# A change to a kernel

A Trainium2 kernel in raw Bass. Each change is traced through the code before it is run; then its result is given, and at the end why.

## The inputs

From the reference program:

~~~python
kernel_name = 'mk_conv_attn_hybrid_d2_conv_nchw768_r4_b6fe8a'
~~~

The reference program's inputs, by name, type and shape:

~~~text
x: float32 [4, 192, 16, 16]
L0_conv_w1: float32 [2, 8, 24, 24]
L0_conv_b1: float32 [2, 8, 24]
L0_conv_w2: float32 [2, 8, 24, 24]
L0_conv_b2: float32 [2, 8, 24]
L1_attn_w_qkv: float32 [192, 576]
L1_attn_b_qkv: float32 [576]
L1_attn_w_proj: float32 [192, 192]
L1_attn_b_proj: float32 [192]
L1_ffn_w_gate: float32 [192, 16]
L1_ffn_expert_bias: float32 [16]
L1_ffn_wg: float32 [16, 192, 384]
L1_ffn_wu: float32 [16, 192, 384]
L1_ffn_wd: float32 [16, 384, 192]
L1_ffn_swg: float32 [192, 384]
L1_ffn_swu: float32 [192, 384]
L1_ffn_swd: float32 [384, 192]
~~~

## The kernel

This version passes the check below. Parts that the changes do not touch are left out, as marked.

~~~python
from contextlib import ExitStack
import numpy as np
import concourse.bass as bass
from concourse import mybir
F32 = mybir.dt.float32
BF16 = mybir.dt.bfloat16
F16 = mybir.dt.float16
F32R = mybir.dt.float32r
I32 = mybir.dt.int32
U32 = mybir.dt.uint32
ALU = mybir.AluOpType
ACT = mybir.ActivationFunctionType
AX = mybir.AxisListType
B, C, H, W = 4, 192, 16, 16
N = H * W
TOK = B * N
NT = TOK // 128
CH = C // 2
WF = W // 2 + 1
MODES = H * WF
MA = 80
# ... lines 22 to 27 left out
HEADS, HD = 12, 16
QUAD = 4
QUADS = HEADS // QUAD
UNITS = 2 * QUADS
LEAD = 3
SPAN = B * UNITS
SCALE = HD ** -0.5
# ... lines 35 to 42 left out
assert 2 * TILES >= HALVES_MAX and 2 * TILES <= 64
assert SURE % 2 == 0 and TILES % 2 == 1
# ... lines 45 to 51 stand in the diff
assert BEFORE * GU <= E * GU - SPECTRAL
# ... lines 53 to 60 stand in the diff
    h, w = np.meshgrid(np.arange(H), np.arange(W), indexing="ij")
    k1, k2 = np.meshgrid(np.arange(H), np.arange(WF), indexing="ij")
    turn = (np.outer(h.ravel(), k1.ravel()) % H) / H + (np.outer(w.ravel(), k2.ravel()) % W) / W
    angle = 2 * np.pi * turn
    forward = np.concatenate([np.cos(angle), -np.sin(angle)], 1) / np.sqrt(N)
    twice = np.where((k2.ravel() == 0) | (k2.ravel() == W // 2), 1.0, 2.0)[:, None]
    real, imag = twice * np.cos(angle).T / np.sqrt(N), -twice * np.sin(angle).T / np.sqrt(N)
    order = np.arange(N).reshape(N // 4, 4).T.ravel()
    inverse = np.zeros((128, 3, N))
# ... lines 70 to 72 left out
    f = np.concatenate([
        forward.reshape(2, 128, 2 * MODES).transpose(1, 0, 2).reshape(128, -1),
        inverse.reshape(128, -1),
        np.eye(128),
        np.tile(np.arange(128), (128, 1)),
# ... lines 78 to 83 stand in the diff
    g = np.concatenate([before, np.ones((128, 128)), upto[:, :E]], 1)
    return f, g.astype(mybir.dt.np(BF16))
F_FWD = 0
F_INV = F_FWD + 2 * 2 * MODES
F_IDENT = F_INV + 3 * N
F_IOTA = F_IDENT + 128
# ... lines 90 to 96 stand in the diff
        def sb(name, shape, dt=F32):
            return ctx.enter_context(nc.sbuf_tensor(name, shape, dt))
# ... lines 99 to 102 left out
        cf = sb("cf", [128, F_ALL - F_IDENT])
        cb = sb("cb", [128, 256 + E], BF16)
        table = lambda start, end: cf[:, start - F_IDENT:end - F_IDENT]
        ident = table(F_IDENT, F_IOTA)
# ... lines 107 to 125 stand in the diff
        clipped = carve(2 * 2 * C).rearrange("p (s c) -> p s c", s=2)
        y_low = carve(B * 2 * C).rearrange("p (b q r c) -> p b q r c", b=B, q=GROUPS, r=2)
        y_high = carve(B * C).rearrange("p (b c) -> p b c", b=B)
        w2 = carve(GROUPS * 2 * GC).rearrange("p (q r o) -> p q r o", q=GROUPS, r=2)
        assert at[0] <= (E - LATE) * GU
# ... lines 131 to 136 left out
        assert at[0] == E * GU
        wgate = sb("wgate", [128, 2, E])
        carve(0, E * GU + 4 * (GU + DN) + 4 * TILE - 40 * N)
        assert at[0] >= (E - LATE) * GU
        qk_sb = carve(2 * QUADS * 2 * N).rearrange("p (s m n) -> p s m n", s=2 * QUADS, m=2)
        q_shifted = carve(QUADS * N).rearrange("p (s n) -> p s n", s=QUADS)
        negmax = carve(QUADS * 2 * 128).rearrange("p (s q f) -> p s q f", s=QUADS, q=2)
        v_sb = carve(2 * 2 * HEADS * 32).rearrange("p (s k h d) -> p s k h d", s=2, k=2, h=HEADS)
# ... lines 145 to 158 stand in the diff
        std = carve(NT)
# ... lines 160 to 170 stand in the diff
        xhat2 = carve(NT * C).rearrange("p (t c) -> p t c", t=NT)
        assert at[0] <= after_xT
        carve(0, after_xT)
        hid_s = carve(FC * 512).rearrange("p (f n) -> p f n", f=FC)
        silu_s = [carve(512) for _ in range(2)]
# ... lines 176 to 181 left out
        temporary = at[0]
# ... lines 183 to 206 left out
        xg = carve(2 * C, x_base + B * 2 * N).rearrange("p (s c) -> p s c", s=2)
# ... lines 208 to 210 left out
        assert at[0] <= after_xT
# ... lines 212 to 215 left out
        assert at[0] <= x_base
        y_back = carve(NT * TOPK * C, 0).rearrange("p (t k c) -> p t k c", t=NT, k=TOPK)
        out_T = carve(B * 2 * N).rearrange("p (b k n) -> p b k n", b=B, k=2)
# ... lines 219 to 221 left out
        bank = [grid[:, i, :] for i in range(QUAD)] + [ctx.enter_context(nc.psum_tensor(f"bank{i}", [128, 512], F32)) for i in range(QUAD, 8)]
        names = """ld_fwd ld_const ld_w1 ld_w2 ld_res ld_attn ld_qkv ld_shared ld_experts ld_late
# ... lines 224 to 230 stand in the diff
        padded_ready ended_ready is_part_ready is_tile_ready id_tile_ready expert_ready used_ready loop_act loop_dve pair_ready slot_pair_ready scattered slot_token_ready
        sg_done su_done silu_s_ready hid_s_ready shared_done shared_ready
        xg_done xgT_ready w_gu_ready w_gu_first w_dn_ready gate_up_done silu_ready hidden_ready hT_done hT_ready down_done y_out_ready
        mixed half_mixed outT_done outT_ready stored""".split()
        S = {n: sem(n) for n in names}
# ... lines 236 to 256 left out
        def max_banks(n):
            i = 0 if n == 0 else 2
            return slice(i, i + 2)
# ... lines 260 to 267 stand in the diff
                    yield bank[(3 * pair + b % 2) % 4][0:MA, 0:2 * C], y_low[0:MA, b].rearrange("p q r c -> p (q r c)")
# ... lines 269 to 272 left out
        def load_blocks(queue, dst, src, sem):
            for k in range(2):
                i, o = slice(BLK * k, BLK * k + BLK), slice(BLK * k, BLK * k + BLK)
                im = slice(IM + BLK * k, IM + BLK * k + BLK)
                block_k = src.rearrange("r (q k) i o -> k r i q o", k=2)[k]
                for r in range(2):
                    queue.dma_start(dst[i, :, r, o], block_k[r]).then_inc(sem, 16)
                    queue.dma_start(dst[im, :, 1 - r, o], block_k[r]).then_inc(sem, 16)
        @block.sync
        def _(sp):
            sp.dma_start(fwd, a["tables_f32"][:, F_FWD:F_INV].rearrange("p (k m) -> p k m", k=2)).then_inc(S["ld_fwd"], 16)
            for b in (1, 3):
                load_pixels(sp, b)
            sp.wait_ge(S["zeroed"], 3)
            load_blocks(sp, w2, a["w2"], S["ld_w2"])
            sp.dma_start(w2[GC:GC + 1, :, :, :], a["b2"].rearrange("r n o -> r (n o)").rearrange("r (q c) -> q r c", c=GC).unsqueeze(0)).then_inc(S["ld_w2"], 16)
            sp.dma_start(inv, a["tables_f32"][:, F_INV:F_IDENT].rearrange("p (k n) -> p k n", k=3)).then_inc(S["ld_const"], 16)
            sp.dma_start(cf[:, :], a["tables_f32"][:, F_IDENT:]).then_inc(S["ld_const"], 16)
# ... lines 291 to 301 stand in the diff
            sp.dma_start(bproj[:, :], a["b_proj"].partition_broadcast(128)).then_inc(S["ld_attn"], 16)
            sp.dma_start(wgate[0:CH, :, :], a["w_gate"].rearrange("(k p) n -> p k n", k=2)).then_inc(S["ld_attn"], 16)
            sp.dma_start(wgate[CH:CH + 1, 1, :], a["expert_bias"].unsqueeze(0)).then_inc(S["ld_attn"], 16)
            sg = shared_gu[0:CH, :].rearrange("p (k f) -> p k f", k=2)
            sp.dma_start(sg[:, :, 0:FF], a["swg"].rearrange("(k p) f -> p k f", k=2)).then_inc(S["ld_shared"], 16)
            sp.dma_start(sg[:, :, FF:], a["swu"].rearrange("(k p) f -> p k f", k=2)).then_inc(S["ld_shared"], 16)
            sp.dma_start(shared_dn[:, :].rearrange("p (k c) -> p k c", k=FC),
                         a["swd"].rearrange("(k p) c -> p k c", k=FC)).then_inc(S["ld_shared"], 16)
            def load_expert(e, sem):
                sp.dma_start(gu_e(e)[:, 0:FF], a["wg"][e][0:128, :]).then_inc(sem, 16)
                sp.dma_start(gu_e(e)[:, FF:2 * FF], a["wu"][e][C - 128:C, :]).then_inc(sem, 16)
                sp.dma_start(gu_e(e)[64:128, 2 * FF:], a["wg"][e][128:C, :]).then_inc(sem, 16)
                sp.dma_start(gu_e(e)[0:64, 2 * FF:], a["wu"][e][0:C - 128, :]).then_inc(sem, 16)
            for e in range(BEFORE):
                load_expert(e, S["ld_experts"])
            for e in range(E):
                sp.dma_start(dn_e(e).rearrange("p (k c) -> p k c", k=FC), a["wd"][e].rearrange("(k p) c -> p k c", k=FC)).then_inc(S["ld_experts"], 16)
            sp.wait_ge(S["tok_ready"], B)
            for e in range(BEFORE, E - LATE):
                load_expert(e, S["ld_late"])
            sp.wait_ge(S["st_done"], UNITS * B)
            for e in range(E - LATE, E):
                load_expert(e, S["ld_late"])
            sp.wait_ge(S["scattered"], 1)
            for t in range(NT):
                sp.dma_start(y_back[:, t].rearrange("p k c -> p (k c)"),
                             pair_rows[TOPK * TILE * t:TOPK * TILE * (t + 1), :].rearrange("(p k) c -> p (k c)", k=TOPK)).then_inc(back[t], 16)
            for b in range(B):
                sp.wait_ge(S["outT_ready"], b + 1)
                sp.dma_start(out[b].rearrange("(k p) h w -> p k (h w)", k=2), out_T[0:CH, b]).then_inc(S["stored"], 16)
            sp.wait_ge(S["stored"], 16 * B)
        @block.gpsimd
        def _(pool):
# ... lines 335 to 337 left out
            nc.gpsimd.memset(pix[:, :, 2 * C:], 0.0).then_inc(S["zeroed"], 1)
# ... lines 339 to 358 stand in the diff
            pool.wait_ge(S["is_tile_ready"], 1)
            nc.gpsimd.tensor_tensor(id_tile, is_tile, pair_id.unsqueeze(2).broadcast_to([128, NT * TOPK, 32]), ALU.mult).then_inc(S["id_tile_ready"], 1)
# ... lines 361 to 402 left out
        def _(act):
# ... lines 404 to 407 left out
            with nc.allow_non_contiguous_dma(reason="a bias per channel"):
                for r in range(2):
                    act.dma_start(b1[IM * r:IM * r + GC, :], a["b1"][r].rearrange("n o -> (n o)").rearrange("(q p) -> p q", p=GC)).then_inc(S["ld_w1"], 16)
            for b in range(B):
                act.wait_ge(S["spec_done"], 2 * b + 1)
                act.activation(spec[:, 0:2, b * MODES:(b + 1) * MODES],
                               bank[2 * b][:, 0:2 * MODES].rearrange("p (q m) -> p q m", q=2), ACT.Copy).then_inc(S["spec_act"], 1)
            act.wait_ge(S["ld_w1"], 10 * 16)
            for v in range(2 * GROUPS):
                bp, q = v // GROUPS, v % GROUPS
                act.wait_ge(S["hid_done"], v + 1)
                act.activation(hid[:, q, bp * 2 * MODES:(bp + 1) * 2 * MODES],
                               bank[4 + v % 4][:, 0:2 * MODES], ACT.Relu, bias=b1[:, q:q + 1]).then_inc(S["hid_ready"], 1)
            act.wait_ge(S["eps_set"], 1)
            act.activation(warm, eps_col, ACT.Sqrt)
            def token_major(s):
                pair, h = s // 2, s % 2
                act.wait_ge(S["tok_done"], s + 1)
                dst = tok[:, 4 * pair + h:4 * pair + h + 3:2, :].rearrange("p b (g i) -> p b g i", i=3)
                src = bank[s][:, 0:3 * 128].rearrange("p (i b g) -> p b g i", i=3, b=2)
                act.activation(dst, src, ACT.Copy).then_inc(S["tok_ready"], 1)
            def deviations(tiles, mv, std_sem):
                act.wait_ge(S[mv], tiles.stop)
# ... lines 431 to 442 stand in the diff
                act.wait_ge(S["v_done"], b + 1)
                if b >= 2:
                    act.wait_ge(S["pv_done"], QUADS * (b - 1))
                act.activation(v_sb[:, b % 2, :, :, 0:HD],
                               bank[7][:, 0:2 * C].rearrange("p (k h d) -> p k h d", k=2, d=HD), ACT.Copy).then_inc(S["v_ready"], 1)
            def tokens_for_experts(b):
                act.wait_ge(S["x2T_done"], b + 1)
                act.activation(x2T[0:CH, b, :, :], x2T_bank(b)[0:CH, :].rearrange("p (k n) -> p k n", k=2), ACT.Copy).then_inc(S["x2T_ready"], 1)
# ... lines 451 to 460 left out
            for s in range(2, 4):
# ... lines 462 to 467 stand in the diff
                xT_rows(b)
            queries_keys(2)
            values(0)
            for n in range(SPAN):
# ... lines 472 to 476 left out
                if n % 2 and (n + 5) // 2 < B * QUADS:
# ... lines 478 to 490 left out
            def columns(t, p):
# ... lines 492 to 494 left out
                act.activation(xgT[:, p], bank[5][:, 0:256].rearrange("p (k n) -> p k n", k=2), ACT.Copy).then_inc(S["xgT_ready"], 1)
            def expert(t, h):
                return act.value_load(expert_i[0:1, bass.ds(2 * t + h, 1)], min_val=0, max_val=E - 1)
            def down_weights(t, p):
                if not (isinstance(t, int) and t < 2):
                    act.wait_ge(S["down_done"], t - 1)
                for h in range(2):
                    act.activation(w_dn[:, p, h, :], dn_e(expert(t, h)), ACT.Copy).then_inc(S["w_dn_ready"], 1)
# ... lines 503 to 507 left out
            def hidden_columns(t):
# ... lines 509 to 511 left out
                act.activation(hiddenT, bank[4][:, 0:FF], ACT.Copy).then_inc(S["hT_ready"], 1)
# ... lines 513 to 525 left out
            act.activation(w_gu[:, 0, 1, :], gu_e(expert(0, 1)), ACT.Copy).then_inc(S["w_gu_first"], 1)
# ... lines 527 to 536 left out
            act.activation(ended_act, eps_col, ACT.Copy).then_inc(S["loop_act"], 1)
            for u in range(FC + 1, 2 * FC):
                shared_silu(u)
            for b in range(B):
                act.wait_ge(S["outT_done"], b + 1)
                act.activation(out_T[0:CH, b, :, :], bank[b][0:CH, :].rearrange("p (k n) -> p k n", k=2), ACT.Copy).then_inc(S["outT_ready"], 1)
        @block.vector
        def _(dve):
            vec = nc.vector
            vec.memset(eps_col, EPS).then_inc(S["eps_set"], 1)
            for b in range(B):
                dve.wait_ge(S["spec_done"], 2 * b + 2)
                vec.tensor_copy(spec[:, 2:4, b * MODES:(b + 1) * MODES],
                                bank[2 * b + 1][:, 0:2 * MODES].rearrange("p (q m) -> p q m", q=2)).then_inc(S["spec_dve"], 1)
                if b == 1:
# ... lines 552 to 569 stand in the diff
                dve.wait_ge(S["img_done"], z + 1)
                vec.tensor_tensor(img[:, pair, 384 * jj:384 * jj + 384], bank[4 + z][:, 0:384],
                                  x_res[:, pair, 384 * jj:384 * jj + 384], ALU.add).then_inc(S["img_ready"], 1)
# ... lines 573 to 579 left out
            def normal(tiles, dst, part, sem_std, sem_rstd, sem_out):
                dve.wait_ge(S[sem_std], part + 1)
                vec.reciprocal(rstd[:, tiles.start:tiles.stop], std[:, tiles.start:tiles.stop]).then_inc(S[sem_rstd], 1)
                dve.wait_ge(S[sem_rstd], part + 1)
# ... lines 584 to 589 stand in the diff
                    dve.wait_ge(S["bias_zeroed"], BIAS_SET)
                dve.wait_ge(S["smax_done"], n + 1)
                if pair == 0 and g >= QUADS:
                    dve.wait_ge(S["rT_done"], g - QUADS + 1)
                col = 64 * pair + HD
                vec.tensor_reduce(negmax[:, g % QUADS, :, col:col + 33:32].rearrange("p q h -> p h q"),
                                  grid[:, max_banks(n), :].rearrange("p h (q n) -> p h q n", q=2), AX.X, ALU.max, negate=True).then_inc(S["smax_ready"], 1)
            def shift_queries(g):
                dve.wait_ge(S["rT_done"], g + 1)
                if g >= QUADS:
                    dve.wait_ge(S["st_done"], 2 * (g - QUADS) + 2)
                vec.tensor_tensor(q_shifted[:, g % QUADS], bank[5][:, 0:N], qk_sb[:, g % (2 * QUADS), 0], ALU.add).then_inc(S["shift_ready"], 1)
            def normalise(quad):
                b, j = quad // QUADS, quad % QUADS
                pv = bank[6][:, 0:N]
# ... lines 605 to 607 left out
                vec.reciprocal(recip, by_query[:, HD::32]).then_inc(S["recip_ready"], 1)
                dve.wait_ge(S["recip_ready"], quad + 1)
                vec.transpose(den, recip.unsqueeze(2).broadcast_to([128, N // 32, 32])).then_inc(S["den_ready"], 1)
# ... lines 611 to 613 left out
                vec.tensor_tensor(o_sb[:, b % 2, j], pv, den, ALU.mult).then_inc(S["norm_ready"], 1)
            def add_attention(b):
                dve.wait_ge(S["proj_done"], b + 1)
                if b == 0:
                    dve.wait_ge(S["tok_b_ready"], 1)
                vec.tensor_tensor(tok[:, 2 * b:2 * b + 2, :], tok_b[:, 2 * b:2 * b + 2, :],
                                  bank[7][:, 0:2 * C].rearrange("p (h c) -> p h c", h=2), ALU.add).then_inc(S["attn_ready"], 1)
            for z in range(3):
                add_input(z)
            for half in range(2):
                statistics(HALVES[half], "stats_ready", "mv_ready", lambda t: dve.wait_ge(S["tok_ready"], 2 * (t // 4) + t % 2 + 1))
# ... lines 625 to 632 stand in the diff
                b, u = n // UNITS, n % UNITS
                if n % 2 and n + 1 < SPAN:
# ... lines 635 to 648 left out
            def shared_hidden(u):
# ... lines 650 to 653 left out
                vec.tensor_tensor(hid_s[:, u % FC, :], silu_s[u % 2], bank[shared_banks(u)[1]][:, :], ALU.mult).then_inc(S["hid_s_ready"], 1)
            def shared_rows(u):
                dve.wait_ge(S["shared_done"], u + 1)
                vec.tensor_tensor(tok_b[:, 2 * u:2 * u + 2, :], tok[:, 2 * u:2 * u + 2, :],
                                  bank[7 - u % 2][:, 0:2 * C].rearrange("p (h c) -> p h c", h=2), ALU.add).then_inc(S["shared_ready"], 1)
# ... lines 659 to 707 left out
            vec.tensor_tensor(is_tile, iota[:, 0:32].unsqueeze(1).broadcast_to([128, pairs, 32]),
                              tile_f.unsqueeze(2).broadcast_to([128, pairs, 32]), ALU.is_equal).then_inc(S["is_tile_ready"], 1)
            vec.tensor_tensor(is_part, iota.unsqueeze(1).broadcast_to([128, pairs, 128]),
                              part_f.unsqueeze(2).broadcast_to([128, pairs, 128]), ALU.is_equal).then_inc(S["is_part_ready"], 1)
# ... lines 712 to 714 left out
            vec.tensor_scalar(pair_i, numbers, 1.0, -1.0, ALU.max, ALU.add).then_inc(S["pair_ready"], 1)
# ... lines 716 to 719 left out
            vec.tensor_scalar(spare, numbers, 0.0, spare_row, ALU.is_equal, ALU.mult).then_inc(S["pair_ready"], 1)
            dve.wait_ge(S["pair_ready"], 2)
            vec.scalar_tensor_tensor(slot_pair, numbers, -1.0, spare, ALU.add, ALU.add).then_inc(S["slot_pair_ready"], 1)
# ... lines 723 to 727 left out
            def hidden_rows(t, p):
# ... lines 729 to 732 left out
                vec.tensor_tensor(hidden[:, p, :], silu[:, p, :], bank[2 + p][:, 0:FF], ALU.mult).then_inc(S["hidden_ready"], 1)
# ... lines 734 to 765 left out
            def mix(t):
                a, b = (tok, tok_b) if t < NT // 2 else (tok_b, tok)
                dve.wait_ge(back[t], 16)
                vec.scalar_tensor_tensor(a[:, t, :], y_back[:, t, 0, :], weight[:, t, 0:1], b[:, t, :], ALU.mult, ALU.add).then_inc(S["half_mixed"], 1)
                dve.wait_ge(S["half_mixed"], t + 1)
                vec.scalar_tensor_tensor(b[:, t, :], y_back[:, t, 1, :], weight[:, t, 1:2], a[:, t, :], ALU.mult, ALU.add).then_inc(S["mixed"], 1)
# ... lines 772 to 782 left out
        def _(pe):
            mm, tr = nc.tensor.matmul, nc.tensor.transpose
# ... lines 785 to 811 left out
            for u, (dst, _) in enumerate(spectrum_units()):
# ... lines 813 to 816 left out
                for q in range(GROUPS):
                    if k < 2:
                        m = (2 * pair + k) * MODES
                        last = mm(dst[:, 2 * q * GC:2 * (q + 1) * GC], hid[:, q, m:m + MA], w2[:, q, :, :], start=True, stop=True)
                    else:
                        for bb in range(2):
                            m = (2 * pair + bb) * MODES + MA
                            for r in range(2):
                                last = mm(dst[IM * r:IM * r + MB, bb * C + q * GC:bb * C + (q + 1) * GC], hid[:, q, m:m + MB],
                                          w2[:, q, r, :], start=True, stop=True)
                last.then_inc(S["y_done"], 1)
            pe.wait_ge(S["ld_const"], 2 * 16)
            def inverse(z):
# ... lines 830 to 833 left out
                for j in range(2):
                    for k in range(3):
                        for bb in range(2):
                            b, rows = 2 * pair + bb, slice(0, 128 if k == 1 else MA)
                            y = y_high[:, b, :] if k == 1 else y_low[0:MA, b, :, k // 2, :]
                            last = mm(bank[4 + z][64 * bb:64 * bb + 64, j * C:(j + 1) * C], inv[rows, k, (2 * jj + j) * 64:(2 * jj + j) * 64 + 64],
                                      y, start=(k == 0), stop=(k == 2))
                last.then_inc(S["img_done"], 1)
            def token_major(s):
# ... lines 843 to 846 left out
                for i in range(3):
                    last = tr(bank[s][:, 128 * i:128 * i + 128], img[:, pair, 256 * i + 128 * h:256 * i + 128 * h + 128], ident)
                last.then_inc(S["tok_done"], 1)
            def xhat_T(b):
# ... lines 851 to 890 stand in the diff
                        pe.wait_ge(S["smax_ready"], n)
                for h in range(2):
                    rows = slice(64 * pair + 32 * h, 64 * pair + 32 * h + 32)
                    last = mm(grid[:, max_banks(n).start + h, qh * N:qh * N + N], qk_sb[rows, g % (2 * QUADS), 0, 128 * qh:128 * qh + 128],
                              qk_sb[rows, g % (2 * QUADS), 1, :], start=True, stop=True)
                if qh == 1:
# ... lines 897 to 905 stand in the diff
                last.then_inc(S["rT_done"], 1)
            def pair_scores(n, kh):
                g, pair = n // 2, n % 2
                if kh == 0:
                    pe.wait_ge(S["shift_ready"], g + 1)
                    if n == SPAN - 2:
                        pe.wait_ge(S["smax_ready"], SPAN)
# ... lines 913 to 916 left out
                for h in range(2):
                    rows = slice(64 * pair + 32 * h, 64 * pair + 32 * h + 32)
                    last = mm(grid[:, score_banks(n).start + h, kh * N:kh * N + N], qk_sb[rows, g % (2 * QUADS), 1, 128 * kh:128 * kh + 128],
                              q_shifted[rows, g % QUADS, :], start=True, stop=True)
                if kh == 1:
                    last.then_inc(S["st_done"], 1)
            def attend(quad):
                b, j, s = quad // QUADS, quad % QUADS, quad % 2
                pe.wait_ge(S["exp_ready"], 2 * quad + 2)
                if j == 0:
                    pe.wait_ge(S["v_ready"], b + 1)
                if quad:
                    pe.wait_ge(S["norm_ready"], quad)
                for kh in range(2):
                    for h in range(QUAD):
                        last = mm(bank[6][32 * h:32 * h + 32, 0:N], v_sb[:, b % 2, kh, QUAD * j + h, :], probs[:, s, h, kh, :],
                                  start=(kh == 0), stop=(kh == 1))
                last.then_inc(S["pv_done"], 1)
            def project_out(b):
                pe.wait_ge(S["norm_ready"], QUADS * (b + 1))
                if b == 0:
                    pe.wait_ge(S["ld_attn"], 8 * 16)
                pe.wait_ge(S["v_ready"], min(b + 2, B))
                if b:
                    pe.wait_ge(S["attn_ready"], b)
                for h in range(2):
                    for j in range(QUADS):
                        last = mm(bank[7][:, h * C:(h + 1) * C], o_sb[:, b % 2, j, 128 * h:128 * h + 128], wproj[:, j, :],
                                  start=(j == 0), stop=(j == QUADS - 1))
# ... lines 946 to 951 left out
            for b in range(2):
# ... lines 953 to 958 stand in the diff
                pair_for_max(0, qh)
# ... lines 960 to 968 left out
            for n in range(SPAN):
# ... lines 970 to 972 left out
                for part in range(2):
                    pair_scores(n, part)
                for part in range(2 if n + LEAD < SPAN else 0):
                    pair_for_max(n + LEAD, part)
# ... lines 977 to 982 left out
                if n % 2 and (n + 5) // 2 < B * QUADS:
                    project_qk((n + 5) // 2)
            def shared_gate_up(u):
                half, f = u // FC, u % FC
                for m in range(2):
                    for b in range(2):
                        for k in range(2):
                            last = mm(bank[shared_banks(u)[m]][:, b * N:(b + 1) * N],
# ... lines 991 to 1010 left out
            def base():
                pe.wait_ge(S["padded_ready"], 1)
                rank = bank[5][:, 0:NT * E].rearrange("p (t e) -> p t e", t=NT)
                mm(rank, padded[0:E, :], before[0:E, 0:E].unsqueeze(1).broadcast_to([E, NT, E]), start=False, stop=True,
                   skip_group_check=True).then_inc(S["base_done"], 1)
                mm(bank[4][0:E, 384:448], upto, padded[0:E, 0:64], start=True, stop=True).then_inc(S["end_done"], 1)
            def slot_tokens():
                pe.wait_ge(S["ended_ready"], 1)
                mm(bank[4][0:1, 448:512], ones[0:E, 0:1], ended[0:E, :], start=True, stop=True)
                pe.wait_ge(S["is_part_ready"], 1)
                pe.wait_ge(S["id_tile_ready"], 1)
                for s in range(NT * TOPK):
                    last = mm(bank[5][:, 128:160], is_part[:, s, :], id_tile[:, s, :], start=(s == 0), stop=(s == NT * TOPK - 1))
                last.then_inc(S["inv_done"], 1)
            def tokens_for_experts(b):
# ... lines 1026 to 1028 left out
                for k in range(2):
                    for h in range(2):
                        last = tr(x2T_bank(b)[0:CH, 256 * k + 128 * h:256 * k + 128 * h + 128], xhat2[:, 2 * b + h, k * CH:(k + 1) * CH], ident)
                last.then_inc(S["x2T_done"], 1)
            def gate_logits(tiles):
                for t in tiles:
                    for k in range(2):
                        last = mm(bank[4][:, t * E:(t + 1) * E], x2T[:, t // 2, k, 128 * (t % 2):128 * (t % 2) + 128],
                                  wgate[:, k, :], start=(k == 0), stop=(k == 1))
                last.then_inc(S["logits_done"], 1)
            pe.wait_ge(S["w_zeroed"], 5)
            pe.wait_ge(S["ld_shared"], 3 * 16)
            pe.wait_ge(S["ld_attn"], 8 * 16)
            attend(3 * B - 1)
            for b in range(2):
                tokens_for_experts(b)
# ... lines 1045 to 1050 stand in the diff
            tokens_for_experts(B - 1)
            pe.wait_ge(S["x2T_ready"], B)
# ... lines 1053 to 1068 left out
            def tokens_T(t, p, half):
# ... lines 1070 to 1072 left out
                tr(bank[5][:, 0:128], xg[:, p, 0:128], ident)
                tr(bank[5][:, 128:256], xg[:, p, C - 128:C], ident).then_inc(S["xg_done"], 1)
# ... lines 1075 to 1086 left out
            def gate_up_tail(p):
                for m in range(2):
                    rows = slice(64 - 64 * m, 128 - 64 * m)
# ... lines 1090 to 1160 left out
    arrays.update(tables_f32=tables[0], tables_bf16=tables[1])
# ... lines 1162 to 1165 left out
~~~

## The check

Each version is built for the chip and then run in the instruction-level simulator with its race detector on. The run must end, and the outputs must be finite and agree with the reference within bounds. A version can fail by a data race, a semaphore race, a deadlock, NaN or inf, wrong values, a read of memory that it has not written, or a refusal by the build. The simulator fills memory that was never written with NaN and refuses most reads of bytes that still belong to an earlier tile. The race detector takes semaphore waits and drains, with what follows from them, as order. Queue order serves between TensorE's matmuls and transposes, except in the row-tile case below; on another engine it does not order a compute instruction's write after an earlier compute instruction's read, whatever the distance. It also counts as data races, when nothing orders them, two engines on one PSUM bank and 32-partition quadrant, reads included; two matmuls from different row tiles of one tiling mode into one bank and quadrant; and two Pool instructions in which different Q7 cores both read or both write the same 16 partitions, the cores being counted from each operand's start partition. A wait on an engine's compute instruction covers its earlier compute instructions. Most reads of SBUF or PSUM bytes last written under another tensor's name are refused, padding included.

## Change 1, to the kernel above

~~~diff
--- before.py
+++ after.py
@@ -45,7 +45,7 @@
 SGU = 2 * 2 * FF
 GU = 2 * FF + FF
 DN = FC * C
-MAIN = 37856
+MAIN = 37696
 LATE = 3
 BEFORE = 3
 SPECTRAL = 2 * 2 * 768 + 3 * N + 4 * C + 3 * B * C + GROUPS * 2 * GC + 2 * GROUPS * B * MODES + B * (2 * C + IM - GC) + GROUPS * 129 + 4 * MODES
@@ -53,8 +53,8 @@
 EPS = 1e-5
 HALVES = (range(0, NT // 2), range(NT // 2, NT))
 NORM_PARTS = (range(0, NT - 2), range(NT - 2, NT))
-QK = 2 * QUADS * 128
-WQ = QK + C
+QK = QUADS * 128
+WQ = 3 * QK + 2 * C
 BIAS_SET = 4
 MEMBER_STEP = 5 + 2 * NT + 3
 def constants():
@@ -78,6 +78,7 @@
         TOPK * (p[:, None] + 128 * np.repeat(np.arange(NT), TOPK)[None, :]) + np.arange(NT * TOPK)[None, :] % TOPK + 1,
         np.tile(HALF * np.arange(64), (128, 1)),
         TOK * TOPK + 1 + p[:, None],
+        (p[:, None] % 32 == HD) * 1.0,
     ], 1).astype(np.float32)
     before = (p[:, None] < p[None, :]) * 1.0
     upto = (p[:, None] <= p[None, :]) * 1.0
@@ -90,7 +91,8 @@
 F_PAIR = F_IOTA + 128
 F_TILE0 = F_PAIR + NT * TOPK
 F_SPARE = F_TILE0 + 64
-F_ALL = F_SPARE + 1
+F_ONE = F_SPARE + 1
+F_ALL = F_ONE + 1
 def program(nc, a, out):
     ctx = ExitStack()
     with ctx:
@@ -107,19 +109,25 @@
         iota = table(F_IOTA, F_PAIR)
         pair_id = table(F_PAIR, F_TILE0)
         tile_start = table(F_TILE0, F_SPARE)[0:E, :]
-        spare_row = table(F_SPARE, F_ALL)
+        spare_row = table(F_SPARE, F_ONE)
+        one_row = table(F_ONE, F_ALL)
         before, ones, upto = cb[:, 0:128], cb[:, 128:256], cb[0:E, 256:256 + E]
         down_all = sb("down_all", [128, E * DN])
         shared_gu = sb("shared_gu", [128, SGU])
         shared_dn = sb("shared_dn", [128, DN])
         tok = sb("tok", [128, NT, C])
         tok_b = sb("tok_b", [128, NT, C])
+        with nc.sbuf_tensor("rounded", [128, MAIN], F32R) as rounded:
+            pass
         main = sb("main", [128, MAIN])
         at = [0]
         def carve(cols, start=None):
             at[0] = (at[0] if start is None else start) + cols
             assert at[0] <= MAIN, at[0]
             return main[:, at[0] - cols:at[0]]
+        def carve_r(cols):
+            carve(cols)
+            return rounded[:, at[0] - cols:at[0]]
         img = carve(2 * 768, E * GU - SPECTRAL).rearrange("p (q f) -> p q f", q=2)
         x_res = carve(2 * 768).rearrange("p (q f) -> p q f", q=2)
         inv = carve(3 * N).rearrange("p (k n) -> p k n", k=3)
@@ -145,14 +153,13 @@
         probs_flat = carve(2 * 8 * N)
         x_base = at[0]
         assert x_base == E * GU + 4 * (GU + DN) + 4 * TILE
-        xT = carve(B * 2 * N).rearrange("p (b k n) -> p b k n", b=B, k=2)
-        wqkv = carve(2 * WQ).rearrange("p (k n) -> p k n", k=2)
-        carve(128)
+        xT = [carve_r(B * 2 * N).rearrange("p (b k n) -> p b k n", b=B, k=2) for _ in range(2)]
         after_xT = at[0]
         probs = probs_flat.rearrange("p (s h k n) -> p s h k n", s=2, h=QUAD, k=2)
         o_sb = carve(2 * 3 * N).rearrange("p (s j n) -> p s j n", s=2, j=3)
         by_query = carve(N)
         recip = carve(N // 32)
+        v_bias_rows = o_sb[:, 0].rearrange("p j n -> p (j n)")[:, 0:QUADS * 128].rearrange("p (j n) -> p j n", j=QUADS)
         den = carve(N)
         stats = carve(NT * 6).rearrange("p (t s) -> p t s", t=NT)
         meanvar = carve(NT * 2).rearrange("p (t s) -> p t s", t=NT)
@@ -160,11 +167,17 @@
         rstd = carve(NT)
         eps_col = sb("eps_col", [128, 1])[:, :]
         warm = sb("warm", [128, 1])[:, :]
+        qk_bias = sb("qk_bias", [128, 2 * QUADS])[:, :]
+        v_bias = sb("v_bias", [128, QUADS])[:, :]
         ended_act = sb("ended_act", [128, 1])[:, :]
         ended_dve = sb("ended_dve", [128, 1])[:, :]
-        wqk_raw = carve(2 * 2 * C).rearrange("p (k n) -> p k n", k=2)
-        xhat = carve(NT * C).rearrange("p (t c) -> p t c", t=NT)
-        carve(0, MAIN - 4 * C)
+        w_raw = carve(5 * C).rearrange("p (m n) -> p m n", m=5)
+        w_all = [carve_r(WQ) for _ in range(2)]
+        w_qk = [w[:, 0:3 * QK].rearrange("p (m n) -> p m n", m=3) for w in w_all]
+        w_v = [w[:, 3 * QK:].rearrange("p (m n) -> p m n", m=2) for w in w_all]
+        xhat = probs_flat[:, 0:NT * C].rearrange("p (t c) -> p t c", t=NT)
+        carve(0, MAIN - 5 * C)
+        bproj_all = carve(C)
         wproj = carve(3 * C).rearrange("p (j n) -> p j n", j=3)
         bproj = carve(C)
         x2T = carve(B * 2 * N, x_base).rearrange("p (b k n) -> p b k n", b=B, k=2)
@@ -224,7 +237,7 @@
         zeroed w_zeroed w_spread bias_zeroed eps_set negated
         spec_done spec_act spec_dve hid_done hid_ready y_done y_clipped y_ready img_done img_ready
         tok_done tok_ready tok_b_ready stats_ready mv_ready std_ready rstd_ready xhat_ready
-        xT_done xT_ready qk_done v_done qk_ready v_ready smax_done smax_ready rT_done shift_ready
+        xT_done xT_ready xT_low bias_ready v_bias_ready v_bias_done out_bias_ready qk_done v_done qk_ready v_ready smax_done smax_ready rT_done shift_ready
         st_done exp_ready pv_done by_query_ready recip_ready den_ready norm_ready proj_done attn_ready
         stats2 mv2 std2 rstd2 xhat2_ready xhat2_stored x2T_done x2T_ready
         logits_done exp_logit_ready route rank_done count_done base_done end_done inv_done
@@ -260,8 +273,8 @@
         def score_banks(n):
             i = 2 if n == SPAN - 2 else 0
             return slice(i, i + 2)
-        def qk_bank(m):
-            return bank[5 if m == 1 else 4]
+        def qk_bank(part):
+            return bank[4 + part][:, 0:N]
         def spectrum_units():
             for pair in range(2):
                 for b in range(2 * pair, 2 * pair + 2):
@@ -291,11 +304,19 @@
             sp.dma_start(cb[:, :], a["tables_bf16"]).then_inc(S["ld_attn"], 16)
             sp.dma_start(x_res, a["x"].rearrange("b c h w -> (b c h w)")
                          .rearrange("(q p f) -> p q f", q=2, p=128)).then_inc(S["ld_res"], 16)
-            sp.wait_ge(S["w_zeroed"], 4)
-            sp.dma_start(wqk_raw[0:CH, :, :], a["w_qkv"][:, 0:2 * C].rearrange("(k p) n -> p k n", k=2)).then_inc(S["ld_qkv"], 16)
-            sp.dma_start(wqk_raw[CH:CH + 1, 1, :], a["b_qkv"][0:2 * C].unsqueeze(0)).then_inc(S["ld_qkv"], 16)
-            sp.dma_start(wqkv[0:CH, :, QK:], a["w_qkv"][:, 2 * C:].rearrange("(k p) n -> p k n", k=2)).then_inc(S["ld_qkv"], 16)
-            sp.dma_start(wqkv[CH:CH + 1, 1, QK:], a["b_qkv"][2 * C:].unsqueeze(0)).then_inc(S["ld_qkv"], 16)
+            sp.wait_ge(S["w_zeroed"], 6)
+            for part, cols in ((0, slice(0, C)), (3, slice(2 * C, 3 * C))):
+                sp.dma_start(w_raw[:, part, :], a["w_qkv"][0:128, cols]).then_inc(S["ld_qkv"], 16)
+            sp.dma_start(w_raw[:, 1, :], a["w_qkv"][C - 128:C, C:2 * C]).then_inc(S["ld_qkv"], 16)
+            sp.dma_start(w_raw[64:128, 2, :], a["w_qkv"][128:C, 0:C]).then_inc(S["ld_qkv"], 16)
+            sp.dma_start(w_raw[0:64, 2, :], a["w_qkv"][0:C - 128, C:2 * C]).then_inc(S["ld_qkv"], 16)
+            sp.dma_start(w_raw[64:128, 4, :], a["w_qkv"][128:C, 2 * C:3 * C]).then_inc(S["ld_qkv"], 16)
+            with nc.allow_non_contiguous_dma(reason="a bias per row"):
+                for r in range(4):
+                    sp.dma_start(qk_bias[32 * r:32 * r + HD, :],
+                                 a["b_qkv"][0:2 * C].rearrange("(j r d) -> r d j", r=4, d=HD)[r]).then_inc(S["ld_qkv"], 16)
+                    sp.dma_start(v_bias[32 * r:32 * r + HD, :],
+                                 a["b_qkv"][2 * C:3 * C].rearrange("(j r d) -> r d j", r=4, d=HD)[r]).then_inc(S["ld_qkv"], 16)
             for r in range(4):
                 sp.dma_start(wproj[32 * r:32 * r + HD, :, :],
                              a["w_proj"].rearrange("(j r d) n -> r d j n", r=4, d=HD)[r]).then_inc(S["ld_attn"], 16)
@@ -339,20 +360,27 @@
             pool.wait_ge(S["zeroed"], 4)
             nc.gpsimd.memset(b1[32:IM, :], 1.0).then_inc(S["zeroed"], 1)
             pool.wait_ge(S["zeroed"], 5)
-            nc.gpsimd.memset(wqkv, 0.0).then_inc(S["w_zeroed"], 1)
+            nc.gpsimd.memset(qk_bias, 0.0).then_inc(S["w_zeroed"], 1)
+            nc.gpsimd.memset(v_bias, 0.0).then_inc(S["w_zeroed"], 1)
+            nc.gpsimd.memset(w_raw[:, 4, :], 0.0).then_inc(S["w_zeroed"], 1)
             nc.gpsimd.memset(wproj, 0.0).then_inc(S["w_zeroed"], 1)
             nc.gpsimd.memset(wgate[:, :, :], 0.0).then_inc(S["w_zeroed"], 1)
-            pool.wait_ge(S["w_zeroed"], 3)
-            nc.gpsimd.memset(wqkv[CH:CH + 1, 1, QK // 2 + HD:QK:32], 1.0).then_inc(S["w_zeroed"], 1)
+            pool.wait_ge(S["w_zeroed"], 5)
             nc.gpsimd.memset(shared_gu[CH:, :], 0.0).then_inc(S["w_zeroed"], 1)
-            pool.wait_ge(S["w_zeroed"], 5)
-            for i, (part, value) in enumerate(((xT[CH:, :, :, :], 0.0), (xT[CH:CH + 1, :, 1, :], 1.0), (negmax, 0.0), (v_sb, 1.0))):
+            pool.wait_ge(S["w_zeroed"], 6)
+            for i, (part, value) in enumerate(((w_qk[0].bitcast(F32), 0.0), (w_qk[1].bitcast(F32), 0.0), (negmax, 0.0), (v_sb, 1.0))):
                 nc.gpsimd.memset(part, value).then_inc(S["bias_zeroed"], 1)
                 pool.wait_ge(S["bias_zeroed"], i + 1)
+            pool.wait_ge(S["out_bias_ready"], 1)
             pool.wait_ge(S["tok_ready"], B)
             pool.wait_ge(S["ld_attn"], 8 * 16)
             nc.gpsimd.tensor_tensor(tok_b[:, :, :], tok[:, :, :],
-                                    bproj[:, :].unsqueeze(1).broadcast_to([128, NT, C]), ALU.add).then_inc(S["tok_b_ready"], 1)
+                                    bproj_all[:, :].unsqueeze(1).broadcast_to([128, NT, C]), ALU.add).then_inc(S["tok_b_ready"], 1)
+            pool.wait_ge(S["v_done"], B)
+            pool.wait_ge(S["qk_done"], B * QUADS)
+            nc.gpsimd.memset(x2T[CH:, :, :, :], 0.0).then_inc(S["bias_zeroed"], 1)
+            pool.wait_ge(S["bias_zeroed"], BIAS_SET + 1)
+            nc.gpsimd.memset(x2T[CH:CH + 1, :, 1, :], 1.0).then_inc(S["bias_zeroed"], 1)
             for t in range(NT):
                 pool.wait_ge(S["xhat2_ready"], t + 1)
                 pool.dma_start(xhat_rows[128 * t:128 * t + 128, :], xhat2[:, t, :]).then_inc(S["xhat2_stored"], 16)
@@ -431,12 +459,15 @@
                 act.activation(std[:, tiles.start:tiles.stop], meanvar[:, tiles.start:tiles.stop, 1], ACT.Sqrt, bias=eps_col).then_inc(S[std_sem], 1)
             def xT_rows(b):
                 act.wait_ge(S["xT_done"], b + 1)
-                act.activation(xT[0:CH, b, :, :], bank[4 + b][0:CH, :].rearrange("p (k n) -> p k n", k=2), ACT.Copy).then_inc(S["xT_ready"], 1)
+                act.activation(xT[0][:, b, :, :], bank[4 + b][:, :].rearrange("p (k n) -> p k n", k=2), ACT.Copy).then_inc(S["xT_ready"], 1)
             def queries_keys(m):
                 act.wait_ge(S["qk_done"], m + 1)
                 if m >= 2 * QUADS:
                     act.wait_ge(S["st_done"], 2 * (m - 2 * QUADS) + 2)
-                act.activation(qk_sb[:, m % (2 * QUADS)], qk_bank(m)[:, :].rearrange("p (m n) -> p m n", m=2), ACT.Copy).then_inc(S["qk_ready"], 1)
+                for part in range(2):
+                    j = part * QUADS + m % QUADS
+                    act.activation(qk_sb[:, m % (2 * QUADS), part], qk_bank(part), ACT.Identity, bias=qk_bias[:, j:j + 1],
+                                   scale=1.0 if part else SCALE).then_inc(S["qk_ready"], 1)
             def values(b):
                 if b == 0:
                     act.wait_ge(S["bias_zeroed"], BIAS_SET)
@@ -462,6 +493,7 @@
                 token_major(s)
             deviations(HALVES[1], "mv_ready", "std_ready")
             act.activation(warm, eps_col, ACT.Exp)
+            act.wait_ge(S["bias_ready"], 2)
             for m in range(2):
                 queries_keys(m)
             for b in range(2, B):
@@ -552,18 +584,28 @@
                     for w, loaded, count in ((w1, "ld_w1", 10), (w2, "ld_w2", 9)):
                         dve.wait_ge(S[loaded], 16 * count)
                         vec.tensor_scalar(w[IM:, :, 0, :], w[IM:, :, 0, :], -1.0, None, ALU.mult).then_inc(S["negated"], 1)
-            dve.wait_ge(S["ld_qkv"], 4 * 16)
-            for part, scale in ((0, SCALE), (1, 1.0)):
-                for k in range(2):
-                    rows = slice(0, CH + k)
-                    vec.tensor_scalar(wqkv[rows, k, part * QK // 2:(part + 1) * QK // 2].rearrange("p (h d) -> p h d", d=32)[:, :, 0:HD],
-                                      wqk_raw[rows, k, part * C:(part + 1) * C].rearrange("p (h d) -> p h d", d=HD), scale, None, ALU.mult).then_inc(S["w_spread"], 1)
+            dve.wait_ge(S["ld_qkv"], 14 * 16)
+            dve.wait_ge(S["bias_zeroed"], 2)
+            def slots(w):
+                return w.rearrange("p m (h d) -> p m h d", d=32)[:, :, :, 0:HD]
+            raw_qk = w_raw[:, 0:3, :].rearrange("p m (h d) -> p m h d", d=HD)
+            for m in range(3):
+                vec.tensor_copy(slots(w_qk[0])[:, m], raw_qk[:, m]).then_inc(S["w_spread"], 1)
+            vec.tensor_copy(w_v[0], w_raw[:, 3:5, :]).then_inc(S["w_spread"], 1)
+            dve.wait_ge(S["w_spread"], 4)
+            for m in range(3):
+                vec.scalar_tensor_tensor(slots(w_qk[1])[:, m], raw_qk[:, m], 1.0, slots(w_qk[0])[:, m].bitcast(F32), ALU.mult, ALU.subtract).then_inc(S["w_spread"], 1)
+            vec.scalar_tensor_tensor(w_v[1], w_raw[:, 3:5, :], 1.0, w_v[0].bitcast(F32), ALU.mult, ALU.subtract).then_inc(S["w_spread"], 1)
             for u, (v, dst) in enumerate(spectrum_units()):
                 dve.wait_ge(S["y_done"], u + 1)
                 c = clipped[0:v.shape[0], u % 2]
                 vec.tensor_scalar(c, v, LAMBDA, -LAMBDA, ALU.min, ALU.max).then_inc(S["y_clipped"], 1)
                 dve.wait_ge(S["y_clipped"], u + 1)
                 vec.tensor_tensor(dst, v, c, ALU.subtract).then_inc(S["y_ready"], 1)
+            dve.wait_ge(S["ld_const"], 2 * 16)
+            vec.tensor_scalar(qk_bias[:, 0:QUADS], qk_bias[:, 0:QUADS], SCALE, None, ALU.mult).then_inc(S["bias_ready"], 1)
+            vec.tensor_scalar(qk_bias[:, QUADS:], qk_bias[:, QUADS:], one_row, None, ALU.add).then_inc(S["bias_ready"], 1)
+            vec.tensor_copy(v_bias_rows, v_bias.unsqueeze(2).broadcast_to([128, QUADS, 128])).then_inc(S["v_bias_ready"], 1)
             dve.wait_ge(S["ld_res"], 16)
             def add_input(z):
                 pair, jj = z // 2, z % 2
@@ -584,6 +626,10 @@
                 for t in tiles:
                     vec.tensor_scalar(dst[:, t, :], tok[:, t, :], meanvar[:, t, 0:1], rstd[:, t:t + 1],
                                       ALU.subtract, ALU.mult).then_inc(S[sem_out], 1)
+            def xT_lows(b):
+                dve.wait_ge(S["xT_ready"], b + 1)
+                vec.tensor_tensor(xT[1][:, b, :, :], bank[4 + b][:, :].rearrange("p (k n) -> p k n", k=2),
+                                  xT[0][:, b, :, :].bitcast(F32), ALU.subtract).then_inc(S["xT_low"], 1)
             def maxima(n):
                 g, pair = n // 2, n % 2
                 if n == 0:
@@ -625,8 +671,15 @@
                 normal(HALVES[half], xhat, half, "std_ready", "rstd_ready", "xhat_ready")
                 if half == 0:
                     add_input(3)
+                    for b in range(2):
+                        xT_lows(b)
+            dve.wait_ge(S["v_bias_done"], 1)
+            dve.wait_ge(S["ld_attn"], 8 * 16)
+            vec.tensor_tensor(bproj_all[:, :], bank[7][:, 0:C], bproj, ALU.add).then_inc(S["out_bias_ready"], 1)
             for n in range(2):
                 maxima(n)
+            for b in range(2, B):
+                xT_lows(b)
             shift_queries(0)
             maxima(2)
             for n in range(SPAN):
@@ -851,40 +904,56 @@
                 if b == 2:
                     pe.wait_ge(S["img_ready"], 4)
                 pe.wait_ge(S["xhat_ready"], 2 * b + 2)
+                if b == 3:
+                    pe.wait_ge(S["out_bias_ready"], 1)
                 for k in range(2):
                     for h in range(2):
-                        last = tr(bank[4 + b][0:CH, 256 * k + 128 * h:256 * k + 128 * h + 128], xhat[:, 2 * b + h, k * CH:(k + 1) * CH], ident)
+                        last = tr(bank[4 + b][:, 256 * k + 128 * h:256 * k + 128 * h + 128], xhat[:, 2 * b + h, k * (C - 128):k * (C - 128) + 128], ident)
                 last.then_inc(S["xT_done"], 1)
+            def mm3(dst, w, x, first=True, last=True):
+                mm(dst, w(0), x(0), start=first, stop=False)
+                mm(dst, w(0), x(1), start=False, stop=False)
+                return mm(dst, w(1), x(0), start=False, stop=last)
             def project_qk(m):
                 b, g = m // QUADS, m % QUADS
+                cols = slice(128 * g, 128 * g + 128)
                 if m == 0:
-                    pe.wait_ge(S["bias_zeroed"], 2)
-                    pe.wait_ge(S["w_spread"], 4)
-                if m < 2:
-                    pe.wait_ge(S["xT_ready"], m + 1)
+                    pe.wait_ge(S["w_spread"], 8)
+                    pe.wait_ge(S["xT_low"], 2)
                 else:
-                    pe.wait_ge(S["xT_ready"], b + 1)
-                    pe.wait_ge(S["qk_ready"], 1 if m == 2 else m)
+                    pe.wait_ge(S["xT_low"], b + 1)
+                    pe.wait_ge(S["qk_ready"], 2 * m)
+                if m >= 3:
+                    pe.wait_ge(S["shift_ready"], m - 2)
                 for part in range(2):
-                    cols = slice(part * QK // 2 + 128 * g, part * QK // 2 + 128 * g + 128)
-                    for k in range(2):
-                        last = mm(qk_bank(m)[:, part * N:part * N + N], wqkv[:, k, cols], xT[:, b, k, :], start=(k == 0), stop=(k == 1))
+                    mm3(qk_bank(part), lambda i: w_qk[i][:, part, cols], lambda i: xT[i][:, b, part, :], True, False)
+                for w, x in ((0, 0), (0, 1), (1, 0)):
+                    for part in range(2):
+                        rows = slice(64 - 64 * part, 128 - 64 * part)
+                        last = mm(qk_bank(part), w_qk[w][rows, 2, cols], xT[x][rows, b, 1 - part, :], start=False, stop=(w == 1))
                 last.then_inc(S["qk_done"], 1)
             def project_v(b):
                 if b == 0:
-                    pe.wait_ge(S["xT_ready"], B)
+                    pe.wait_ge(S["xT_low"], B)
                 elif b == 1:
                     pe.wait_ge(S["v_ready"], 1)
                 else:
                     pe.wait_ge(S["attn_ready"], b - 1)
                 for h in range(2):
-                    for k in range(2):
-                        last = mm(bank[7][:, h * C:(h + 1) * C], xT[:, b, k, 128 * h:128 * h + 128], wqkv[:, k, QK:WQ], start=(k == 0), stop=(k == 1))
+                    cols = slice(128 * h, 128 * h + 128)
+                    mm3(bank[7][:, h * C:(h + 1) * C], lambda i: xT[i][:, b, 0, cols], lambda i: w_v[i][:, 0, :], True, False)
+                    last = mm3(bank[7][:, h * C:(h + 1) * C], lambda i: xT[i][64:128, b, 1, cols], lambda i: w_v[i][64:128, 1, :], False, True)
                 last.then_inc(S["v_done"], 1)
+            def out_bias():
+                pe.wait_ge(S["v_bias_ready"], 1)
+                pe.wait_ge(S["ld_attn"], 8 * 16)
+                for j in range(QUADS):
+                    last = mm(bank[7][:, 0:C], v_bias_rows[:, j, :], wproj[:, j, :], start=(j == 0), stop=(j == QUADS - 1))
+                last.then_inc(S["v_bias_done"], 1)
             def pair_for_max(n, qh):
                 g, pair = n // 2, n % 2
                 if qh == 0:
-                    pe.wait_ge(S["qk_ready"], g + 1)
+                    pe.wait_ge(S["qk_ready"], 2 * g + 2)
                     if n < 2:
                         pe.wait_ge(S["tok_ready"], 2 * n + 2)
                     else:
@@ -897,9 +966,8 @@
                     last.then_inc(S["smax_done"], 1)
             def maxima_rows(g):
                 pe.wait_ge(S["smax_ready"], 2 * g + 2)
-                if g == 0:
-                    pe.wait_ge(S["qk_ready"], 2)
-                else:
+                pe.wait_ge(S["qk_ready"], 2 * min(g + 2 if g else 3, B * QUADS))
+                if g:
                     pe.wait_ge(S["shift_ready"], g)
                 for qh in range(2):
                     last = tr(bank[5][:, 128 * qh:128 * qh + 128], negmax[:, g % QUADS, qh, :], ident)
@@ -953,6 +1021,7 @@
                 xhat_T(b)
             for s in range(2, 4):
                 token_major(s)
+            out_bias()
             for m in range(2):
                 project_qk(m)
             for qh in range(2):
@@ -1045,6 +1114,7 @@
             project_out(B - 1)
             tokens_for_experts(2)
             pe.wait_ge(S["x2T_ready"], 2)
+            pe.wait_ge(S["bias_zeroed"], BIAS_SET + 2)
             shared_gate_up(0)
             pe.wait_ge(S["x2T_ready"], B - 1)
             gate_logits(NORM_PARTS[0])
~~~

### Trace

**Step 1. Hunks in order.**
- MAIN falls from 37856 to 37696. QK becomes 384 and WQ becomes 1536.
- One table column, F_ONE, is added (`one_row`).
- `rounded` (F32R) takes the slot that `main` then takes again, and `carve_r` cuts from it.
- xT becomes a high/low pair. wqkv goes. `v_bias_rows` lies in o_sb.
- qk_bias, v_bias, w_raw and w_all are new, xhat moves into probs_flat, and bproj_all is new.
- Semaphores xT_low, bias_ready, v_bias_ready, v_bias_done and out_bias_ready are added.
- `qk_bank(m)` (bank 5 only for m == 1, otherwise 4) becomes `qk_bank(part)`, so every project_qk writes banks 4 and 5.
- SP: new loads, 14 increments of ld_qkv, wait on w_zeroed 6. Pool: new memsets, and late x2T memsets.
- ACT: xT rows 0:128, two Identity copies per m, bias_ready wait.
- DVE: weight split, biases, xT_lows, bproj_all.
- PE: three-term products, out_bias, and new waits in xhat_T, project_qk, project_v, pair_for_max, maxima_rows and before shared_gate_up.

**Step 2. Is there room, and do carves collide?** FF and E are in left-out lines. FF=384, E=16 and TILE=128 fit the printed asserts: GU=1152, DN=576, E*GU=18432, x_base=18432+6912+512=25856. xT takes 4096, so after_xT=29952. o_sb to rstd take 2136, w_raw 960 and w_all 3072, ending at 36120. bproj_all starts at 37696-960=36736, so nothing overlaps under those values. MAIN shrinks by 160 while the added tensors are about ten words, so the total does not grow. xhat needs 1536 of the 4096 columns of probs_flat, and probs are first written after st_done, which PE issues after the transposes that read xhat.

**Step 3. Are all bytes written before they are read?** w_raw parts 0, 1 and 3 are loaded on 128 rows. Part 2 gets rows 64:128 and 0:64. Part 4 is zeroed, then rows 64:128 are loaded. Loads: 2+1+1+1+1+8=14, matching `14 * 16`. The gaps of w_qk are zeroed under `rounded`, and DVE waits for bias_zeroed 2. x2T rows 96:128 are now written under `main` by Pool after v_done 4 and qk_done 12; PE waits for `BIAS_SET + 2`. All have a writer under the same name.

**Step 4. Is w_zeroed 5 on PE now too small?** The order is qk_bias 1, v_bias 2, w_raw 3, wproj 4, wgate 5, shared_gu 6. PE still waits for 5, but also for ld_shared 48, and SP issues those loads after its wait for 6. That wait carries the order.

**Step 5. Is the arithmetic right?** xT[1] holds channels 64:192 (`k * (C - 128)`). Part 0: channels 0:128, then rows 64:128 of xT k=1, which are 128:192. Part 1: channels 64:192, then rows 0:64 of k=0. Values use 0:128 plus rows 64:128 of k=1. The query bias is scaled once by SCALE, and keys gain 1.0 at row 16 of each 32. The value bias moves through wproj into bproj_all, valid because probabilities are normalised. The products agree.

**Step 6. PSUM flags and row tiles.** Bank 4 gets its K=64 matmuls only from rows 64:128, bank 5 only from rows 0:64. Bank 7 takes rows 64:128 only. Each group starts once; in project_v the h=1 start comes after the h=0 group is complete, and the Trainium skill says a start clears bits, not data. xT_lows has one PSUM input. No conflict here.

**Step 7. out_bias and bank 7.** token_major(2) and (3) transpose pair 1 of img, whose last part comes from add_input(3), the DVE read of bank 7; the wait itself is left out. DVE then reads out_bias, and xhat_T(3) waits for out_bias_ready. DVE reaches v_bias_done after xT_lows(0), (1), which need only xhat_T(0), (1), issued earlier. No cycle is visible.

**Step 8. Bank 5, now shared by every project_qk and every maxima_rows.** Before the change only m == 1 put queries or keys there, so the old code needed no order between later project_qk calls and shift_queries. Now three parties meet:
- project_qk(m) writes bank 5 (part 1), and ACT reads it, raising qk_ready to 2(m+1).
- maxima_rows(g) writes `bank[5][:, 0:256]`, and DVE reads it in `shift_queries(g)`, raising shift_ready to g+1.

Printed waits: project_qk(m), m >= 3, has `pe.wait_ge(S["shift_ready"], m - 2)` and `pe.wait_ge(S["qk_ready"], 2 * m)`. maxima_rows(g) has `2 * min(g + 2 if g else 3, B * QUADS)` and shift_ready g.

The calls of maxima_rows are in left-out lines, so both placements are tried for g=1. project_qk(3) is at the end of trip n=1. pair_scores(2) on trip n=2 waits for shift_ready 2, so maxima_rows(1) is issued before it.

**Step 9. Case one: maxima_rows(1) before project_qk(3).** Its wait is qk_ready 6, exactly project_qk(2), so that side is tight. project_qk(3) then overwrites bank 5, which shift_queries(1) must have read, so shift_ready 2 is needed. It waits for 3-2=1, which only covers shift_queries(0), and which pair_scores(0) has already met. qk_ready 6 is ACT's work on m=2 and says nothing of DVE. Could pair_for_max(4) close it? It waits for smax_ready 4, which maxima_rows(1) itself already needed, so it precedes the transpose. It does not close.

**Step 10. Case two: maxima_rows(1) after project_qk(3), at the top of n=2.** Then ACT's read for m=3 must be over: qk_ready 8. The printed wait is 6. pair_for_max(6), which needs 8, comes on trip n=3, too late. This case does not close either.

**Step 11. First, middle, last.** g=0 waits for 6, covering project_qk(2) if that comes first, which is sound. m=7 at n=9: shift_ready 5 against 6 needed for maxima_rows(5), the same gap. m=11 at n=17: 9 against 10. The count is short by one on every in-loop trip. The Trainium skill says two engines on one bank and quadrant at once collide, reads included. A wait in the left-out lines of the loop could still cover it, such as one belonging to attend or project_out. The printed attend and project_out wait on norm_ready, exp_ready, v_ready, ld_attn and attn_ready, and none of these is tied to shift_queries(g) on the same trip.

**Step 12. Weighing.** Steps 2 to 7 show no fault. The bank 5 handover is short in either issue order, so a PE write would be unordered with a DVE or ACT read of bank 5, in case one first at project_qk(3). The forecast is a data race; the doubt lies in the unseen loop lines.

Verdict before the run: it fails with a data race (chance of passing: 36 in 100).

### Result

The version failed with a data race.

~~~text
PsumBankConflict: PSUM bank conflict (core 0): DVE READ(bank5) and the earlier PE WRITE(bank5) both use PSUM bank 5, partitions 0-31, and nothing orders them: the earlier instruction is PE instruction #283 and engine DVE is only synchronized with PE instructions through #271.
Prior Instruction I-2618 :  PE Matmult out=[dt.float32@bank5_set:[[512, 128], [1, 256]]] in=[dt.float32r@rounded_set+26624:[[37696, 128], [1, 256]], dt.float32r@rounded_set+33432:[[37696, 128], [1, 128]]] start_tensor_calc=True stop_tensor_calc=False tile_size=(128, 128) tile_position=(0, 0) 
Current Instruction I-1415 : DVE TensorTensor wait:S[rT_done]>=2 out=[dt.float32@main_set+18944:[[37696, 128], [1, 256]]] in=[dt.float32@bank5_set:[[512, 128], [1, 256]], dt.float32@main_set+16128:[[37696, 128], [1, 256]]] op=AluOpType.add  update:S[shift_ready]++1
~~~

## Trying a fix

Step 9, its case one: offset 26624 is `xT[0]`, b=1, k=1, so I-2618 (#283) opens `project_qk(3)` on bank 5; I-1415 is `shift_queries(1)`, whose `rT_done` 2 reaches only #271. PE must wait for `shift_ready` `m - 1`, at every m from 3.

~~~diff
--- before.py
+++ after.py
@@ -925,5 +925,5 @@
                     pe.wait_ge(S["qk_ready"], 2 * m)
                 if m >= 3:
-                    pe.wait_ge(S["shift_ready"], m - 2)
+                    pe.wait_ge(S["shift_ready"], m - 1)
                 for part in range(2):
                     mm3(qk_bank(part), lambda i: w_qk[i][:, part, cols], lambda i: xT[i][:, b, part, :], True, False)
~~~

With count 2 at m=3 and 10 at m=11, the write to bank 5 follows the read in `shift_queries(m - 2)`. The transposes it reads precede `project_qk(m)`, and `pair_scores(2)` on the next trip needs the same count, so a deadlock is unlikely unless a left-out DVE step needs work from between them. `maxima_rows` already covers ACT with `qk_ready` `2 * (g + 2)`. The space is unchanged; a later hidden fault is the main doubt. Chance of passing: 82 in 100.

The patched version passed the check.

The run confirms that the wait for `m - 1` clears the reported race and hangs nowhere; the patched version was not run on a chip. It cures the fault. The wait stands in front of both parts, so it also holds the part 0 products, which go to bank 4 and did not need it. It gives up the overlap of `project_qk(m)` with `shift_queries(m - 2)`. The forecast's order of transposes before `project_qk(m)` rests, beyond m = 3, on left-out calls. No other printed place needs mending.

## Why change 1 failed

The deciding rule is that PE and DVE on one PSUM bank and quadrant need an order, reads included. It stands in the check's description and on the PSUM page of the Trainium skill. Before the change, `bank[5 if m == 1 else 4]` kept every m >= 2 off bank 5, and `maxima_rows(0)` waited for qk_ready 2. A chip could be harmed too: by that page an overlap raises `PSUM_COLLISION` with wrong data, and by the code an earlier write replaces the maxima with keys (not run).

The trace in hindsight. Step 9 decided it, and its "3-2=1" against the needed shift_ready 2 recounts correctly. A false statement, without effect on the verdict, is step 5's "xT[1] holds channels 64:192" names the low half of the pair, while `k * (C - 128)` puts channels 64:192 in the k = 1 block of both xT[0] and xT[1].

Steps 8 and 10 rested on left-out calls of `maxima_rows`. The result settles case one for g = 1, so the qk_ready 8 of case two was not needed. Step 11's doubt about a hidden wait is settled for m = 3; its gaps at m = 7 (5 against 6) and m = 11 (9 against 10) recount correctly, but no message shows them. Step 2's assumed sizes fit the printed offsets. The patched version passed with the parts that steps 3 to 7 checked left as they were.

To carry over. When a change sends more calls through a PSUM bank that another exchange between engines uses, work out for each such call which earlier access by another engine must be over. Compare its semaphore value with what the waits in front of the call cover, taking both possible issue orders if the call site is not shown.
